# A change to a kernel

A Trainium2 kernel in raw Bass. Each change is traced through the code before it is run; then its result is given, and at the end why.

## The inputs

From the reference program:

~~~python
kernel_name = 'mk_conv_preact_d2_conv_nchw256_f6e5a5'
~~~

The reference program's inputs, by name, type and shape:

~~~text
x: float32 [1, 256, 96, 96]
L0_conv_Wq: float32 [256, 256]
L0_conv_bq: float32 [256]
L0_conv_Wk: float32 [256, 256]
L0_conv_bk: float32 [256]
L0_conv_Wv: float32 [256, 256]
L0_conv_bv: float32 [256]
L1_conv_Wc: float32 [256, 256]
L1_conv_bc: float32 [256]
L1_conv_Woff: float32 [4, 2, 256]
L1_conv_boff: float32 [4, 2]
L1_conv_Wwt: float32 [4, 256]
L1_conv_bwt: float32 [4]
~~~

## The kernel

This version passes the check below. Parts that the changes do not touch are left out, as marked.

~~~python
import itertools
from contextlib import ExitStack
import numpy as np
import concourse.bass as bass
from concourse import mybir
F32 = mybir.dt.float32
BF16 = mybir.dt.bfloat16
F32R = mybir.dt.float32r
U32 = mybir.dt.uint32
ALU = mybir.AluOpType
ACT = mybir.ActivationFunctionType
AX_X = mybir.AxisListType.X
ds = bass.ds
P = 128
C, H, W = 256, 96, 96
HW = H * W
CB = C // P
NT = HW // P
# ... lines 19 to 21 left out
HEADS = 4
# ... lines 23 to 26 left out
CHUNK = 512
NCH = HW // CHUNK
QCH = 768
NQ = HW // QCH
# ... lines 31 to 36 stand in the diff
THIRD = HW // 3
THIRD_TILES = THIRD // P
def bf16_bits(a):
    u = np.ascontiguousarray(a, np.float32).view(np.uint32).astype(np.uint64)
    return ((u + 0x7FFF + ((u >> 16) & 1)) >> 16).astype(np.uint16)
def from_bits(b):
    return (b.astype(np.uint32) << 16).view(np.float32)
def split3(a):
    out = []
    for _ in range(SPLITS):
        out.append(bf16_bits(a.astype(np.float32)))
        a = a - from_bits(out[-1])
    return out
def high_bits(a):
    u = a.astype(np.float32).view(np.uint32).astype(np.uint64)
    return (((u + 0x7FF + ((u >> 12) & 1)) >> 12) << 12).astype(np.uint32).view(np.float32)
def shape_constants():
# ... lines 54 to 67 left out
    ana = np.zeros((P, NT, P), np.uint16)
    ana[:, :, :STACK] = np.stack([b1, b2, b3], 0).reshape(STACK, NT, P).transpose(2, 1, 0)
    high = high_bits(basis)
    syn = np.concatenate([high, (basis - high).astype(np.float32), high])
    sel = np.zeros((STACK, 2, STACK), np.float32)
    for s in range(SPLITS):
        for to in range(3):
            for j in range(n):
                sel[s * ROWS + j, 0, to * ROWS + j] = 2.0 if 2 * n_a <= j < 2 * n_a + 2 * n_p else 1.0
            for j in range(n_a):
                sel[s * ROWS + j, 1, to * ROWS + n_a + j] = 1.0
                sel[s * ROWS + n_a + j, 1, to * ROWS + j] = -1.0
    group = np.zeros((P, P), np.float32)
    for c in range(P):
        group[c, c // PER_GROUP * PER_GROUP:(c // PER_GROUP + 1) * PER_GROUP] = 1.0 / PER_GROUP
    pick = np.zeros((P, 3, P), np.float32)
    for s in range(SPLITS):
        for t in range(3):
            for c in range(P):
                pick[s * BLOCKS + 3 * (3 * c + t) % BLOCKS, t, c] = 1.0
    grid = np.zeros((P, NT, NFLOW), np.float32)
# ... lines 89 to 96 stand in the diff
def build(nc, x, WqT, bq, WvT, bv, WpT, bp, out):
    const = shape_constants()
    k_ = {n: nc.inline_tensor(a, name="const_" + n).ap() for n, a in const.items()}
# ... lines 100 to 102 left out
    with ExitStack() as ctx:
        def sb(name, shape, dt=F32):
            return ctx.enter_context(nc.sbuf_tensor(name, shape, dt))
        def sem(name):
            return ctx.enter_context(nc.semaphore(name))
        ps = ctx.enter_context(nc.psum_tensor("ps", [P, 8, CHUNK], F32))
        xs = sb("xs", [P, CB, HW])
        ident = sb("ident", [P, P])
        identb = sb("identb", [P, P], BF16)
        group = sb("group", [P, P])
# ... lines 113 to 116 left out
        def link(eng, ins):
            linked[0] += 1
            ins.then_inc(link_sem, 1)
            eng.wait_ge(link_sem, linked[0])
# ... lines 121 to 125 left out
        def column(name, n=1):
            if name not in col:
                col[name] = (sum(w for _, w in col.values()), n)
            a, w = col[name]
            return small[:, a:a + w]
        for nme in ("mean", "var", "rstd", "nmr", "mg", "mn", "sc", "bvp", "mean1", "var1", "rstd1", "nmr1"):
            column(nme, CB)
        for nme in ("d", "e", "std", "mx_", "ptp", "rp", "less_mn"):
            column(nme, CB)
        column("eps", 1)
# ... lines 136 to 141 stand in the diff
            v = sb0("v", [P, CB, HW])
            pick_mask = sb0("pick_mask", [P, CB * 2 * P])
            pick = pick_mask[:, 0:3 * P // 2].bitcast(BF16).rearrange("p (t c) -> p t c", t=3)
# ... lines 145 to 152 left out
            sel = late_first[0:STACK, 0:2 * STACK].rearrange("p (a n) -> p a n", a=2)
# ... lines 154 to 158 left out
            def synthesis(n):
                nc.gpsimd.dma_start(syn_ring[n % 2], k_["syn"][:, columns(n)]).then_inc(syn_landed[n % 2], 16)
            with ExitStack() as c1:
                def sb1(name, shape, dt=F32):
                    return c1.enter_context(nc.sbuf_tensor(name, shape, dt))
                ana = sb1("ana", [P, NT, P], BF16)
# ... lines 165 to 181 left out
                bq_landed = sem("bq_landed")
# ... lines 183 to 213 left out
                with nc.Block(no_gpsimd_drain=True) as block:
                    @block.sync
                    def _(sp):
                        for t in range(CB):
                            first = 0
                            for i, n in enumerate(PIECES[t]):
                                here = slice(first * CHUNK, (first + n) * CHUNK)
                                sp.dma_start(xs[:, t, here], x_c[t][:, here]).then_inc(x_landed[t][i], 16)
                                first += n
                            if t == 0:
                                sp.dma_start(group[:, :], k_["group"]).then_inc(c_landed, 16)
                                sp.dma_start(wv[:, :, :], WvT.rearrange("(t p) n -> p t n", p=P)).then_inc(w_landed, 16)
                                sp.dma_start(column("bvp"), bv).then_inc(w_landed, 16)
                        sp.dma_start(ana[:, :, :], k_["ana"].bitcast(BF16)).then_inc(ana_landed, 16)
                        sp.dma_start(identb[:, :], k_["identb"].bitcast(BF16)).then_inc(bq_landed, 16)
                        sp.dma_start(wq[:, :, :], WqT.rearrange("(t p) n -> p t n", p=P)).then_inc(bq_landed, 16)
                        sp.dma_start(wp[:, :, :], WpT.rearrange("(t p) n -> p t n", p=P)).then_inc(bq_landed, 16)
                        sp.dma_start(pick, k_["pick"].bitcast(BF16)).then_inc(bq_landed, 16)
# ... lines 232 to 240 stand in the diff
                        V = nc.vector
                        V.memset(column("one"), 1.0).then_inc(cst_ready, 1)
                        V.memset(column("eps"), EPS).then_inc(cst_ready, 1)
# ... lines 244 to 259 left out
                        def normalise(t):
# ... lines 261 to 271 left out
                            V.tensor_tensor(e, sq, var, ALU.add).then_inc(var_in, 1)
# ... lines 273 to 276 left out
                            V.scalar_tensor_tensor(nmr, mg, -1.0, rstd, ALU.mult, ALU.mult).then_inc(norm_ready, 1)
                            if t == 0:
                                dve.wait_ge(w_landed, 32)
                            V.tensor_scalar(wvs[:, t, :], wv[:, t, :], rstd, None, ALU.mult).then_inc(wvs_ready, 1)
# ... lines 281 to 296 left out
                        V.tensor_tensor(column("bvp"), column("bvp"), ps[:, 7, 4:6], ALU.add).then_inc(bvp_ready, 1)
# ... lines 298 to 321 left out
                        def rounded(n, u):
                            dve.wait_ge(abs_free, n + (CB * NQ + 1))
                            dve.wait_ge(transposed, n + 1)
                            V.tensor_scalar(u_ring[u][:, :], t_ring[u][:, :], ROUND, -ROUND,
                                            ALU.add, ALU.add).then_inc(u_ready, 1)
# ... lines 327 to 339 left out
                    def _(pool):
                        G = nc.gpsimd
                        done = [0]
                        def chain(ins):
# ... lines 344 to 350 stand in the diff
                        chain(G.tensor_copy(bqp[1], bq_rest))
                        chain(G.tensor_tensor(bq_rest, bq_rest, bqp[1], ALU.subtract))
                        chain(G.tensor_copy(bqp[2], bq_rest))
                        for i in range(3):
                            o = bq_row if i else bq_sum
                            chain(G.tensor_scalar(o, bqp[i], column("eye3")[0:3, i:i + 1], 0.0, ALU.mult, ALU.add))
                            if i:
                                chain(G.tensor_tensor(bq_sum if i == 1 else bqs[0:3, :], bq_sum, bq_row, ALU.add))
                        for t in range(CB):
                            chain(G.tensor_scalar(wp[:, t, C:C + 2 * HEADS], wp[:, t, C:C + 2 * HEADS], W / (W - 1.0), 0.0, ALU.mult, ALU.add))
                        for n in range(2):
                            synthesis(n)
                        for t in range(CB):
                            pool.wait_ge(scale_ready, t + 1)
                            with pool.Fori(0, NQ // 2) as j:
                                for u in range(2):
# ... lines 367 to 370 left out
                                    nc.gpsimd.tensor_scalar(t_ring[u][:, :], a_ring[u][:, :], column("less_mn")[:, t:t + 1],
                                                            column("sc")[:, t:t + 1], ALU.add, ALU.mult).then_inc(abs_free, 1)
                    @block.scalar
                    def _(act):
                        S = nc.scalar
# ... lines 376 to 379 left out
                        def absolute(t, j, u):
                            S.activation(a_ring[u][:, :], xs[:, t, ds(j * (2 * QCH) + u * QCH, QCH)], ACT.Abs,
                                         scale=column("rstd")[:, t:t + 1], bias=column("nmr")[:, t:t + 1]).then_inc(abs_ready, 1)
                        def v_out(n, chunk, ob, bank):
                            act.wait_ge(v_psum, n + 1)
                            S.activation(v[:, ob, ds(chunk * CHUNK, CHUNK)], ps[:, bank, :], ACT.Identity,
                                         bias=column("bvp")[:, ob:ob + 1]).then_inc(v_free, 1)
# ... lines 387 to 421 left out
                    def _(pe):
                        T = nc.tensor
# ... lines 424 to 488 left out
                        def four_steps(t, j, last=False):
                            for i in range(4):
# ... lines 491 to 496 left out
                                for k in range(QT):
                                    m = T.matmul(coef_psum(t), ana[:, ds(j * (4 * QT) + (i * QT + k), 1), :]
                                                 .rearrange("p a n -> p (a n)"),
                                                 qt_ring[u][:, k, :], start=False, stop=False, skip_group_check=True)
                                m.then_inc(qt_free, 1)
                        def coef_psum(t):
                            return ps[:, 6, t * P:(t + 1) * P]
# ... lines 504 to 510 stand in the diff
                            with pe.Fori(0, FOURS - (t == CB - 1)) as j:
                                four_steps(t, j)
# ... lines 513 to 515 left out
            with ExitStack() as c3:
# ... lines 517 to 523 left out
                grid = sb0("grid", [P, NT, NFLOW])
                zeros = sb0("zeros", [W, C])[:, :]
                ROUNDS = NCH // 3
                TPC = CHUNK // P
                LAG = 4
# ... lines 529 to 579 left out
                def sb3(name, shape, dt=F32):
                    return c3.enter_context(nc.sbuf_tensor(name, shape, dt))
# ... lines 582 to 584 left out
                PAIRS = NT // 2
# ... lines 586 to 589 left out
                ON_PE = [[(k, q) for k in range(HEADS) for q in range(4) if (k, q) not in mine] for mine in ON_DVE]
                ND = [len(mine) for mine in ON_DVE]
                NP = [len(mine) for mine in ON_PE]
                HALF = 5
                TURNS = []
                for t in range(NT + 1):
                    rest = [(t - 1, n) for n in range(HALF, ND[kind(t - 1)])] if t > 0 else []
                    first = [(t, n) for n in range(HALF)] if t < NT else []
                    both = itertools.zip_longest(rest, first)
                    TURNS.append([a for two in both for a in two if a is not None])
                PLACE = {a: i for i, a in enumerate(itertools.chain(*TURNS))}
                SIZES = [1, 3, 8] + [12] * 5
                MOST = max(SIZES)
                FIRST = [sum(SIZES[:g]) for g in range(len(SIZES))]
                assert sum(SIZES) == NT
                GROUP_OF = [g for g, n in enumerate(SIZES) for _ in range(n)]
                UP_FRONT = 3
                FLOWS_AHEAD = 20
                weights = sb3("weights", [P, NT, HEADS, 4])
                wsum = sb3("wsum", [P, NT])
                index = sb3("index", [P, NT, HEADS], U32)
# ... lines 611 to 617 stand in the diff
                off = sb3("off", [P, MOST, 2 * HEADS])
                row = sb3("row", [P, MOST, HEADS])
                tent = sb3("tent", [P, 2, MOST, 2 * HEADS])
                top = sb3("top", [P, MOST])
                expo = sb3("expo", [P, MOST, HEADS])
                total = sb3("total", [P, MOST])
# ... lines 624 to 630 stand in the diff
                RING = 4
                assert len(places) == DIAGS + RING * HEADS
                def place_of(t, k):
                    return DIAGS + t % RING * HEADS + k
                def use_of(t):
                    return t // RING + 1
                ROLLED = (FIRST[5] - FLOWS_AHEAD) // 2
                NO_FLOWS = (NT - FLOWS_AHEAD) // 2
                assert (ROLLED - FIRST[4] // 2 + FLOWS_AHEAD // 2) % (MOST // 2) == 0 and ROLLED % 2 == 0 and NO_FLOWS % 2 == 0
# ... lines 640 to 646 stand in the diff
                mean1_in = sem("mean1_in")
                mean1_out = sem("mean1_out")
                var1_in = sem("var1_in")
# ... lines 650 to 657 left out
                bias_ready = sem("bias_ready1")
                flow_psum = sem("flow_psum")
                flow_taken = sem("flow_taken")
# ... lines 661 to 664 left out
                expo_in = sem("expo_in")
                expo_out = sem("expo_out")
                weights_ready = sem("weights_ready")
# ... lines 668 to 674 stand in the diff
                sample_ready = sem("sample_ready")
                projected = sem("projected")
                out_ready = sem("out_ready")
                written = sem("written")
# ... lines 679 to 684 stand in the diff
                    return PLACE[t, n] + 1
                def last_of_head(t, k):
                    return max(n for n, (head, _) in enumerate(ON_DVE[kind(t)]) if head == k)
                def diags_by(t):
                    return sum(NP[kind(i)] for i in range(t + 1))
                def used_by(t, k):
                    return t * HEADS + k + 1
                with nc.Block(no_gpsimd_drain=True) as block:
                    @block.sync
                    def _(sp):
                        sp.wait_ge(parts_ready, 2)
                        sp.dma_start(bias_row[:, :], bp.rearrange("(a n) -> a n", a=1).broadcast_to([P, NPROJ])).then_inc(grid_landed, 16)
                        sp.dma_start(grid[:, :, :], k_["grid"]).then_inc(grid_landed, 16)
                        sp.wait_ge(zeros_ready, 1)
                        sp.dma_start(table[0:W, 0:C], zeros).then_inc(edges_stored, 16)
                        sp.dma_start(table[HW:HW + W, C:2 * C], zeros).then_inc(edges_stored, 16)
                        def store(n):
                            u = n % SLOTS
                            for h in range(2):
                                sp.wait_ge(stage_ready, 2 * n + h + 1)
# ... lines 705 to 711 left out
                        for p in range(LAST):
                            sp.wait_ge(out_ready, p + 1)
                            sp.dma_start(out_c[:, :, p * 2 * P:(p + 1) * 2 * P], xs[:, :, p * 2 * P:(p + 1) * 2 * P]) \
                                .then_inc(written, 16)
                        for i in range(2):
                            sp.wait_ge(out_ready, LAST + 1 + i)
                            here = slice((NT - 2 + i) * P, (NT - 1 + i) * P)
                            sp.dma_start(out_c[:, :, here], xs[:, :, here]).then_inc(written, 16)
                        sp.wait_ge(written, 16 * (PAIRS + 1))
                    @block.gpsimd
                    def _(pool):
                        nc.gpsimd.memset(zeros, 0.0).then_inc(zeros_ready, 1)
# ... lines 724 to 731 left out
                        for n in range(NCH + LAG):
# ... lines 733 to 740 left out
                            here = columns(n - LAG)
# ... lines 742 to 747 left out
                        for t in range(NT):
                            if t in FIRST:
                                pool.wait_ge(index_ready, GROUP_OF[t] + 1)
# ... lines 751 to 759 left out
                    def _(dve):
# ... lines 761 to 768 left out
                        def square_sums(n):
                            for cb in range(CB):
# ... lines 771 to 773 left out
                                V.tensor_tensor(s2_ring[n % 2][cb][:, :], sq_ring[cb][:, :], ps[:, 2 * cb + 1, :],
                                                ALU.add).then_inc(s2_ready, 1)
# ... lines 776 to 800 left out
                        def product(n):
# ... lines 802 to 805 left out
                            V.scalar_tensor_tensor(v[:, :, columns(n)], both, 1.0, v[:, :, columns(n)],
                                                   ALU.add, ALU.mult).then_inc(y_ready, 1)
# ... lines 808 to 841 left out
                        V.tensor_tensor(column("e"), column("mean"), mv[:, 1, :], ALU.add).then_inc(var1_in, 1)
                        link(dve, V.tensor_scalar(column("mg"), ps[:, 0, 0:2], -1.0, None, ALU.mult))
                        for t in range(CB):
                            V.tensor_scalar(first_x[:, t, :], xs[:, t, 0:P], column("mg")[:, t:t + 1], None,
                                            ALU.add).then_inc(first_ready, 1)
                        dve.wait_ge(std1_out, 1)
                        link(dve, V.reciprocal(column("rstd1"), column("std")))
                        V.tensor_tensor(wps[:, :, HEADS_COLS], wp[:, :, HEADS_COLS],
                                        column("rstd1")[:, :, None].broadcast_to([P, CB, NFLOW]), ALU.mult).then_inc(wps_ready, 1)
                        dve.wait_ge(wide_ready, 1)
                        for t in range(CB):
                            V.tensor_scalar(mg_wide[:, t, :], ones_row[:, :], column("mg")[:, t:t + 1], None,
                                            ALU.mult).then_inc(wide_ready, 1)
# ... lines 855 to 857 left out
                        def locate(g):
# ... lines 859 to 862 left out
                            V.tensor_tensor(pos[:, r, :], both, grid[:, t0:t0 + n, :], ALU.add).then_inc(flow_taken, 1)
                            dve.wait_ge(flow_taken, g + 1)
                            at = pos[:, r, 0:2 * HEADS]
# ... lines 866 to 871 left out
                            V.tensor_scalar(index[:, t0:t0 + n, :], row[:, r, :], float(W), None, ALU.add).then_inc(index_ready, 1)
                            V.tensor_tensor(off[:, r, :], low[:, r, :], at, ALU.subtract).then_inc(off_ready, 1)
# ... lines 874 to 880 left out
                        def weigh(g):
                            n, t0 = SIZES[g], FIRST[g]
                            r = slice(0, n)
                            dve.wait_ge(expo_out, g + 1)
                            link(dve, V.tensor_reduce(total[:, r], expo[:, r, :], AX_X, ALU.add))
                            link(dve, V.reciprocal(share[:, r], total[:, r]))
                            link(dve, V.tensor_tensor(expo[:, r, :], expo[:, r, :], share[:, r, None].broadcast_to([P, n, HEADS]),
                                                      ALU.mult))
                            dve.wait_ge(tent_ready, g + 1)
                            for i in range(2):
                                ins = V.tensor_tensor(wy[:, i, r, :], pairs_of(tent[:, i, r, :], 1), expo[:, r, :], ALU.mult)
                            link(dve, ins)
                            for i in range(2):
                                for j in range(2):
                                    ins = V.tensor_tensor(weights[:, t0:t0 + n, :, 2 * i + j], pairs_of(tent[:, i, r, :], 0),
                                                          wy[:, j, r, :], ALU.mult)
# ... lines 897 to 902 stand in the diff
                        up_front = FIRST[UP_FRONT]
                        locate(0)
                        soften(0)
                        dve.wait_ge(bias_out, 1)
                        link(dve, shift(SIZES[0], up_front))
# ... lines 908 to 910 left out
                        for t in range(CB):
                            V.tensor_scalar(wps[:, t, 0:C], wp[:, t, 0:C], column("rstd1")[:, t:t + 1], None,
                                            ALU.mult).then_inc(wps_ready, 1)
                        weigh(1)
                        locate(2)
# ... lines 916 to 923 stand in the diff
                            k, q = mine[n]
                            if n == 0 or mine[n - 1][0] != k:
                                dve.wait_ge(landed[place_of(t, k)], 16 * use_of(t))
                            if n == len(mine) - 1:
                                if p >= 2:
                                    dve.wait_ge(turned, p - 1)
# ... lines 930 to 932 left out
                            corner, weight = places[place_of(t, k)][:, q * C:(q + 1) * C], weights[:, t, k, q:q + 1]
                            if n == 0:
                                if p >= 1:
                                    dve.wait_ge(added, added_by(t - 2, ND[kind(t - 2)] - 1))
                                V.tensor_scalar(to, corner, weight, None, ALU.mult).then_inc(added, 1)
                            else:
                                dve.wait_ge(added, added_by(t, n - 1))
                                V.scalar_tensor_tensor(to, corner, weight, ps[:, DVE_SUM, i * C:(i + 1) * C],
                                                       ALU.mult, ALU.add).then_inc(added, 1)
                        def join(t):
# ... lines 943 to 945 left out
                            V.tensor_tensor(sums[p % 2][:, i, :], ps[:, PE_SUM[i], 0:C], sums[p % 2][:, i, :], ALU.add) \
                                .then_inc(joined, 1)
                        def result(p):
                            dve.wait_ge(projected, p + 1)
                            here = xs[:, :, p * 2 * P:(p + 1) * 2 * P]
                            V.tensor_tensor(here, ps[:, PROJECT[p % 2], :].rearrange("p (c n) -> p c n", c=CB), here,
                                            ALU.add).then_inc(out_ready, 1)
                        for p in range(PAIRS):
                            for g in range(UP_FRONT, len(SIZES)):
                                if max(FIRST[g] // 2 - 4, 0) == p:
                                    locate(g)
                                    soften(g)
                            for a in TURNS[2 * p]:
                                add(*a)
                            if p >= 1:
                                join(2 * p - 1)
                            if p == LAST:
                                result(p - 3)
# ... lines 964 to 969 stand in the diff
                            if p == LAST:
                                result(p - 2)
                            elif p >= 3:
                                result(p - 3)
                        for a in TURNS[NT]:
                            add(*a)
                        join(NT - 1)
                        result(LAST - 1)
                        for i in range(2):
                            dve.wait_ge(projected, LAST + 1 + i)
                            here = xs[:, :, (NT - 2 + i) * P:(NT - 1 + i) * P]
                            V.tensor_tensor(here, ps[:, LAST_PROJECT[i], 0:2 * P].rearrange("p (c n) -> p c n", c=CB), here,
                                            ALU.add).then_inc(out_ready, 1)
                    @block.scalar
                    def _(act):
                        S = nc.scalar
                        def v_out(i):
                            chunk, bank = LATE_V[i]
                            act.wait_ge(late_v_psum, i + 1)
                            S.activation(v[:, 1, chunk * CHUNK:(chunk + 1) * CHUNK], ps[:, bank, :], ACT.Identity,
                                         bias=column("bvp")[:, 1:2]).then_inc(late_v_out, 1)
# ... lines 991 to 997 left out
                        def root(n, cb):
                            act.wait_ge(s2_ready, 2 * n + cb + 1)
                            S.activation(s2_ring[n % 2][cb][:, :], s2_ring[n % 2][cb][:, :], ACT.Sqrt).then_inc(root_ready, 1)
# ... lines 1001 to 1004 left out
                        def fill(n):
                            act.wait_ge(max_done, 2 * (n - 1) + 1)
                            S.copy(ps[:, 4, :], bias_q[:, :]).then_inc(bias_filled, 1)
                        def fill_second(n):
                            act.wait_ge(max_done, 2 * n)
                            S.copy(ps[:, 5, :], bias_q[:, :]).then_inc(second_filled, 1)
                        def leave(n, h):
# ... lines 1012 to 1014 left out
                            S.copy(stage[n % SLOTS][h].rearrange("p a c -> p (a c)"), ps[:, 6 + h, :]).then_inc(stage_ready, 1)
                        act.wait_ge(bias_psum, 1)
                        S.copy(bias_q[:, :], ps[:, 1, :]).then_inc(bias_kept, 1)
# ... lines 1018 to 1048 left out
                        S.activation(column("std"), ps[:, 3, 0:2], ACT.Sqrt, bias=column("eps")).then_inc(std1_out, 1)
                        def tents(g):
                            r = slice(0, SIZES[g])
                            act.wait_ge(off_ready, g + 1)
                            if g > 0:
                                act.wait_ge(weights_ready, g)
                            S.activation(tent[:, 0, r, :], off[:, r, :], ACT.Abs).then_inc(dist_ready, 1)
                            S.activation(tent[:, 1, r, :], off[:, r, :], ACT.Abs, bias=column("one")).then_inc(dist_ready, 1)
                            act.wait_ge(expo_in, g + 1)
                            S.activation(expo[:, r, :], expo[:, r, :], ACT.Exp).then_inc(expo_out, 1)
                            act.wait_ge(dist_ready, 2 * g + 2)
                            S.activation(tent[:, :, r, :], tent[:, :, r, :], ACT.Relu, scale=-1.0, bias=column("one")) \
                                .then_inc(tent_ready, 1)
                        def diags(t):
                            if t in FIRST:
                                act.wait_ge(weights_ready, GROUP_OF[t] + 1)
                            if t >= DIAGS:
                                act.wait_ge(used, used_by(t - DIAGS, HEADS - 1))
# ... lines 1067 to 1076 stand in the diff
                                act.wait_ge(projected, p - 1)
                            S.copy(sample[p % 2].rearrange("p c n -> p (c n)"), ps[:, TURNED[p % 2], :]).then_inc(sample_ready, 1)
                        def fetch(p):
                            if p - 2 >= ROLLED:
                                act.wait_ge(flow_psum, 2 * (p - 1) + FLOWS_AHEAD)
                            t = 2 * p + FLOWS_AHEAD
                            S.copy(ahead[p % 2], xs[:, :, t * P:(t + 2) * P]).then_inc(ahead_ready, 1)
                        for g in range(UP_FRONT):
# ... lines 1085 to 1090 stand in the diff
                            for g in range(UP_FRONT, len(SIZES)):
                                if max(FIRST[g] // 2 - 4, 0) == p:
                                    tents(g)
                            if p + 1 < PAIRS:
# ... lines 1095 to 1105 stand in the diff
                                act.wait_ge(projected, LAST - 1)
                            S.copy(sample[LAST % 2][:, :, i * P:(i + 1) * P],
                                   ps[:, LAST_TURNED[i], 0:2 * P].rearrange("p (c n) -> p c n", c=CB)).then_inc(sample_ready, 1)
                    @block.tensor
                    def _(pe):
                        T = nc.tensor
                        def v_unit(i):
# ... lines 1113 to 1115 left out
                            for kb in range(CB):
                                m = T.matmul(ps[:, bank, :], wvs[:, kb, P:2 * P], xs[:, kb, chunk * CHUNK:(chunk + 1) * CHUNK],
                                             start=kb == 0, stop=kb == CB - 1)
                            m.then_inc(late_v_psum, 1)
                        def bias_rows(bank):
                            return T.matmul(ps[:, bank, :].rearrange("p (a c) -> p a c", a=2), ones[:, :],
                                            bqs[:, None, :].broadcast_to([P, 2, C]), start=True, stop=True)
# ... lines 1123 to 1155 left out
                        def spread(n):
# ... lines 1157 to 1165 left out
                            T.matmul(ps[:, spread_bank(n), :], pick[:, n % 3, :], mask, start=True, stop=True).then_inc(mask_psum, 1)
                        def turn(n):
                            pe.wait_ge(x1_ready, 2 * n + 2)
                            for h in range(2):
# ... lines 1170 to 1173 left out
                                for a in range(2):
                                    for cb in range(CB):
                                        at = chunk_of(n) * CHUNK + (2 * h + a) * P
# ... lines 1177 to 1216 left out
                        T.matmul(ps[:, 3, 0:2], group[:, :], column("e"), start=True, stop=True).then_inc(var1_out, 1)
# ... lines 1218 to 1251 left out
                        NP_PAIR = NP[0] + NP[1]
                        def combine(at, u, i, of=(0, 1), first=False):
                            mine = ON_PE[of[i]]
                            pe.wait_ge(diag_ready, at(NP_PAIR, sum(NP[o] for o in of[:i + 1])))
                            if not first:
                                pe.wait_ge(joined, at(2, i - 1))
                            for n, (k, q) in enumerate(mine):
                                a = place_of(2 * u + i, k)
                                if n == 0 or mine[n - 1][0] != k:
                                    pe.wait_ge(landed[a], at(8, 16 - 8 * u))
                                m = T.matmul(ps[:, PE_SUM[i], 0:C], diag[2 * u + i][n], places[a][:, q * C:(q + 1) * C],
# ... lines 1263 to 1272 stand in the diff
                                    m = T.transpose(ps[:, TURNED[u], a:a + P], sums[u][:, i, cb * P:(cb + 1) * P], ident[:, :])
                            m.then_inc(turned, 1)
                        def project(at, u, full=True):
# ... lines 1276 to 1298 stand in the diff
                            m.then_inc(turned, 1)
                        def last_project(i):
# ... lines 1301 to 1307 stand in the diff
                                o = ps[:, LAST_PROJECT[i], cb * P:(cb + 1) * P]
# ... lines 1309 to 1315 stand in the diff
                            return nc.Fori(0, n, engines=bass.OrderedEngineSet([engine]), head_slot={engine: 0})
# ... lines 1317 to 1330 stand in the diff
                            one_pair(pair(p), p % 2, lambda: [flows(t) for t in more_flows], p)
                            flowed = more_flows.stop
                        with block_loop((NO_FLOWS - ROLLED) // (MOST // 2)) as turn_of_group:
                            with pe.Fori(0, MOST // 4) as two:
                                for u in range(2):
                                    def at(a, b):
                                        return turn_of_group * (a * MOST // 2) + two * (2 * a) + (a * (ROLLED + u) + b)
                                    def later_flows():
                                        if u == 0:
                                            pe.wait_ge(flow_taken, turn_of_group + 5)
                                        pe.wait_ge(ahead_ready, at(1, 1 - ROLLED))
# ... lines 1342 to 1344 left out
                                    one_pair(at, u, later_flows)
                        with block_loop((LAST - 1 - NO_FLOWS) // 2) as two:
                            for u in range(2):
                                def at(a, b):
                                    return two * (2 * a) + (a * (NO_FLOWS + u) + b)
                                one_pair(at, u, lambda: None)
                        now = pair(LAST - 1)
                        one_pair(now, 0, lambda: project(back(now, 2), 0))
# ... lines 1353 to 1358 stand in the diff
                        project(back(now, 1), 0)
                        last_project(0)
                        last_transpose(1)
                        last_project(1)
def kernel(**inputs):
# ... lines 1364 to 1366 left out
    g = {n: np.asarray(a) for n, a in inputs.items()}
    laid = {
        "x": g["x"],
        "WqT": g["L0_conv_Wq"].T, "bq": g["L0_conv_bq"],
        "WvT": g["L0_conv_Wv"].T, "bv": g["L0_conv_bv"].reshape(CB, P).T,
        "WpT": np.concatenate([g["L1_conv_Wc"], g["L1_conv_Woff"].reshape(2 * HEADS, C), g["L1_conv_Wwt"]]).T,
        "bp": np.concatenate([g["L1_conv_bc"], g["L1_conv_boff"].reshape(-1), g["L1_conv_bwt"]]),
# ... lines 1374 to 1385 left out
~~~

## The check

Each version is built for the chip and then run in the instruction-level simulator with its race detector on. The run must end, and the outputs must be finite and agree with the reference within bounds. A version can fail by a data race, a semaphore race, a deadlock, NaN or inf, wrong values, a read of memory that it has not written, or a refusal by the build. The simulator fills memory that was never written with NaN and refuses most reads of bytes that still belong to an earlier tile.

## Change 1, to the kernel above

~~~diff
--- before.py
+++ after.py
@@ -31,6 +31,7 @@
 QT = QCH // P
 CUT = int(0.05 * (H // 2))
 SPLITS = 3
+CROSS = SPLITS * SPLITS
 ROWS = 32
 STACK = SPLITS * ROWS
 BLOCKS = 8
@@ -89,8 +90,11 @@
     gx, gy = xx.reshape(NT, P).T, yy.reshape(NT, P).T
     grid[..., 0:2 * HEADS:2] = (gx * (W / (W - 1.0)) - 0.5)[:, :, None]
     grid[..., 1:2 * HEADS:2] = (gy * (H / (H - 1.0)) - 0.5)[:, :, None]
+    less = np.zeros((CROSS, 2), np.float32)
+    for j in range(CROSS):
+        less[j] = -float(j % SPLITS >= 1), -float(j % SPLITS >= 2)
     return {
-        "ana": ana, "syn": syn, "sel": sel, "group": group,
+        "less": less, "ana": ana, "syn": syn, "sel": sel, "group": group,
         "pick": bf16_bits(pick), "grid": grid,
         "ident": np.eye(P, dtype=np.float32), "identb": bf16_bits(np.eye(P)),
     }
@@ -136,6 +140,7 @@
         column("mv", 2 * CB)
         column("one", 1)
         column("eye3", 3)
+        column("less", 2)
         with ExitStack() as c0:
             def sb0(name, shape, dt=F32):
                 return c0.enter_context(nc.sbuf_tensor(name, shape, dt))
@@ -232,9 +237,10 @@
                         for r in range(3):
                             sp.dma_start(bq3[r:r + 1, :], bq.rearrange("(a n) -> a n", a=1)).then_inc(bq_landed, 16)
                         sp.dma_start(column("eye3")[0:3, :], k_["ident"][0:3, 0:3]).then_inc(bq_landed, 16)
+                        sp.dma_start(column("less")[0:CROSS, :], k_["less"]).then_inc(bq_landed, 16)
                         sp.dma_start(ident[:, :], k_["ident"]).then_inc(bq_landed, 16)
                         sp.dma_start(sel, k_["sel"]).then_inc(sel_landed, 16)
-                        sp.wait_ge(bq_landed, 16 * 9)
+                        sp.wait_ge(bq_landed, 16 * 10)
                         sp.wait_ge(ana_landed, 16)
                     @block.vector
                     def _(dve):
@@ -344,7 +350,7 @@
                             done[0] += 1
                             ins.then_inc(bias_step, 1)
                             pool.wait_ge(bias_step, done[0])
-                        pool.wait_ge(bq_landed, 16 * 9)
+                        pool.wait_ge(bq_landed, 16 * 10)
                         pool.wait_ge(cst_ready, 5)
                         chain(G.tensor_copy(bqp[0], bq3[:, :]))
                         chain(G.tensor_tensor(bq_rest, bq3[:, :], bqp[0], ALU.subtract))
@@ -504,7 +510,7 @@
                         def nothing(t, start):
                             T.matmul(coef_psum(t), mask[:, 0:P], mask[:, 0:P], start=start, stop=not start, skip_group_check=True)
                         pe.wait_ge(cst_ready, 5)
-                        pe.wait_ge(bq_landed, 16 * 9)
+                        pe.wait_ge(bq_landed, 16 * 10)
                         turn(0, 0)
                         for t in range(CB):
                             nothing(t, True)
@@ -611,7 +617,7 @@
                 wps = sb3("wps", [P, CB, NPROJ])
                 mg_wide = sb3("mg_wide", [P, CB, P])
                 first_x = late_first[:, :].rearrange("p (c n) -> p c n", c=CB)
-                bias = sb3("bias", [P, C])
+                bias_rest = sb3("bias_rest", [CROSS, C])
                 pos = sb3("pos", [P, MOST, NFLOW])
                 low = sb3("low", [P, MOST, 2 * HEADS])
                 base = sb3("base", [P, MOST, 2 * HEADS])
@@ -624,7 +630,7 @@
                 share = sb3("share", [P, MOST])
                 wy = sb3("wy", [P, 2, MOST, HEADS])
                 DIAGS = 4
-                assert max(NP) < 8
+                assert max(NP) <= 8
                 v_flat = v[:, :, :].rearrange("p c n -> p (c n)")
                 places = [v_flat[:, i * QUAD:(i + 1) * QUAD] for i in range(CB * HW // QUAD)]
                 places += [stage_all[:, i, :] for i in range(2)]
@@ -640,7 +646,11 @@
                 ahead = [sb3(f"ahead{i}", [P, CB, 2 * P])[:, :, :] for i in range(2)]
                 ahead_ready = sem("ahead_ready")
                 diag = [[a[:, n * P:(n + 1) * P] for n in range(max(NP))] for a in places[:DIAGS]]
-                diag_sum = [a[:, 7 * P:8 * P] for a in places[:DIAGS]]
+                part9 = sb3("part9", [P, NT, CROSS], BF16)
+                rest = sb3("rest", [P, FIRST[UP_FRONT]])
+                wsum_in = [sb3(f"wsum_in{i}", [P, 2, CROSS], BF16) for i in range(2)]
+                rows = [sb3(f"rows{i}", [CROSS, 2 * P], BF16) for i in range(2)]
+                bias9 = sb3("bias9", [CROSS, C], BF16)
                 sums = [wq[:, :, :], wvs[:, :, :]]
                 sample = [pick_mask[:, :].rearrange("p (c n) -> p c n", c=CB), sb3("sample1", [P, CB, 2 * P])[:, :, :]]
                 grid_landed = sem("grid_landed")
@@ -668,7 +678,10 @@
                 landed = {i: sem(f"landed{i}") for i in range(DIAGS, len(places))}
                 added = sem("added")
                 diag_ready = sem("diag_ready")
-                sum_ready = sem("sum_ready")
+                wsum_split = sem("wsum_split")
+                wsum_in_ready = sem("wsum_in_ready")
+                rows_turned = sem("rows_turned")
+                rows_kept = sem("rows_kept")
                 used = sem("used")
                 joined = sem("joined")
                 turned = sem("turned")
@@ -679,6 +692,8 @@
                 PE_SUM, DVE_SUM, TURNED, PROJECT = (0, 1), 2, (3, 4), (5, 6)
                 LAST = PAIRS - 1
                 LAST_TURNED, LAST_PROJECT = (TURNED[LAST % 2], PE_SUM[0]), (PROJECT[LAST % 2], 7)
+                def rows_psum(u):
+                    return ps[0:CROSS, TURNED[u], 0:P].bitcast(BF16)
                 def flow_bank(g):
                     return (1, 4, 5)[g] if g < UP_FRONT else 7
                 def added_by(t, n):
@@ -897,6 +912,26 @@
                             link(dve, ins)
                             V.tensor_reduce(wsum[:, t0:t0 + n], weights[:, t0:t0 + n, :, :].rearrange("p t k q -> p t (k q)"),
                                             AX_X, ALU.add).then_inc(weights_ready, 1)
+                        def split_sums(a, b):
+                            n = b - a
+                            whole = wsum[:, a:b]
+                            for s in range(SPLITS):
+                                here = part9[:, a:b, s * SPLITS:(s + 1) * SPLITS]
+                                to_three = V.tensor_copy(here, whole[:, :, None].broadcast_to([P, n, SPLITS]))
+                                if s == SPLITS - 1:
+                                    to_three.then_inc(wsum_split, 1)
+                                else:
+                                    link(dve, to_three)
+                                    link(dve, V.tensor_tensor(rest[:, 0:n], whole, here[:, :, 0], ALU.subtract))
+                                    whole = rest[:, 0:n]
+                        def split_bias():
+                            whole = ps[0:CROSS, 3, 0:C]
+                            for s in range(2):
+                                link(dve, V.tensor_copy(bias9[:, :], whole))
+                                link(dve, V.scalar_tensor_tensor(bias_rest[:, :], bias9[:, :], column("less")[0:CROSS, s:s + 1],
+                                                                 whole, ALU.mult, ALU.add))
+                                whole = bias_rest[:, :]
+                            V.tensor_copy(bias9[:, :], whole).then_inc(bias_ready, 1)
                         to_all = ps[:, 2, None, HEADS_COLS]
                         def shift(a, b):
                             return V.tensor_tensor(grid[:, a:b, :], to_all.broadcast_to([P, b - a, NFLOW]), grid[:, a:b, :], ALU.add)
@@ -916,8 +951,10 @@
                         soften(2)
                         weigh(2)
                         dve.wait_ge(bias_out, 2)
-                        V.tensor_copy(bias[:, :], ps[:, 3, 0:C]).then_inc(bias_ready, 1)
                         link(dve, shift(up_front, NT))
+                        dve.wait_ge(weights_ready, UP_FRONT)
+                        split_sums(0, up_front)
+                        split_bias()
                         def add(t, n):
                             p, i = t // 2, t % 2
                             mine = ON_DVE[kind(t)]
@@ -964,6 +1001,8 @@
                             for g in range(UP_FRONT, len(SIZES)):
                                 if FIRST[g] // 2 - 3 == p:
                                     weigh(g)
+                                    dve.wait_ge(weights_ready, g + 1)
+                                    split_sums(FIRST[g], FIRST[g] + SIZES[g])
                             for a in TURNS[2 * p + 1]:
                                 add(*a)
                             join(2 * p)
@@ -1067,10 +1106,19 @@
                             for n, (k, q) in enumerate(ON_PE[kind(t)]):
                                 S.activation(diag[t % DIAGS][n], ident[:, :], ACT.Copy, scale=weights[:, t, k, q:q + 1]) \
                                     .then_inc(diag_ready, 1)
-                        def diag_sums(t):
-                            if t >= DIAGS:
-                                act.wait_ge(projected, (t - DIAGS) // 2 + 1)
-                            S.activation(diag_sum[t % DIAGS], ident[:, :], ACT.Copy, scale=wsum[:, t:t + 1]).then_inc(sum_ready, 1)
+                        def hand_sums(p):
+                            g = GROUP_OF[2 * p]
+                            if 2 * p in FIRST:
+                                act.wait_ge(wsum_split, max(g - UP_FRONT + 2, 1))
+                            S.copy(wsum_in[p % 2][:, :, :], part9[:, 2 * p:2 * p + 2, :]).then_inc(wsum_in_ready, 1)
+                        def keep_rows(p):
+                            if p >= 1:
+                                act.wait_ge(turned, p)
+                            else:
+                                act.wait_ge(rows_turned, 1)
+                            if p >= 2:
+                                act.wait_ge(projected, p - 1)
+                            S.copy(rows[p % 2][:, :], rows_psum(p % 2)).then_inc(rows_kept, 1)
                         def keep(p):
                             act.wait_ge(turned, p + 1)
                             if p >= 2:
@@ -1085,6 +1133,7 @@
                             tents(g)
                             if g < 2:
                                 diags(g)
+                        hand_sums(0)
                         for p in range(PAIRS):
                             if ROLLED <= p + 1 < NO_FLOWS:
                                 fetch(p + 1)
@@ -1095,11 +1144,12 @@
                                 for t in range(2 * p + 2, 2 * p + 4):
                                     diags(t)
                             if p >= 1:
+                                keep_rows(p - 1)
+                            if p + 1 < PAIRS:
+                                hand_sums(p + 1)
+                            if p >= 1:
                                 keep(p - 1)
-                                for t in range(2 * p - 2, 2 * p):
-                                    diag_sums(t)
-                        for t in range(NT - 2, NT):
-                            diag_sums(t)
+                        keep_rows(LAST)
                         for i in range(2):
                             act.wait_ge(turned, LAST + 1 + i)
                             if i == 0:
@@ -1263,10 +1313,19 @@
                                              start=n == 0, stop=n == len(mine) - 1)
                                 if n == len(mine) - 1 or mine[n + 1][0] != k:
                                     m.then_inc(used, 1)
-                        def transpose(at, u, full=True):
+                        def turn_sums(at, u, p=None):
+                            if p == 0:
+                                pe.wait_ge(bias_ready, 1)
+                            pe.wait_ge(wsum_in_ready, at(1, 1))
+                            if p is None or p >= 2:
+                                pe.wait_ge(sample_ready, at(1, -1))
+                            for i in range(2):
+                                m = T.transpose(rows_psum(u)[:, i * P:(i + 1) * P], wsum_in[u][:, i, :], identb[:, :])
+                            if p == 0:
+                                m.then_inc(rows_turned, 1)
+                        def transpose(at, u):
+                            pe.wait_ge(rows_kept, at(1, 1))
                             pe.wait_ge(joined, at(2, 2))
-                            if full:
-                                pe.wait_ge(sample_ready, at(1, -1))
                             for i in range(2):
                                 for cb in range(CB):
                                     a = cb * 2 * P + i * P
@@ -1276,23 +1335,20 @@
                             pe.wait_ge(sample_ready, at(1, 1))
                             if full:
                                 pe.wait_ge(out_ready, at(1, -1))
-                            pe.wait_ge(sum_ready, at(2, 2))
                             for cb in range(CB):
                                 o = ps[:, PROJECT[u], cb * 2 * P:(cb + 1) * 2 * P]
                                 for kb in range(CB):
                                     T.matmul(o, wps[:, kb, cb * P:(cb + 1) * P], sample[u][:, kb, :], start=kb == 0, stop=False)
-                                for i in range(2):
-                                    m = T.matmul(o[:, i * P:(i + 1) * P], bias[:, cb * P:(cb + 1) * P],
-                                                 diag_sum[2 * u + i], start=False, stop=i == 1)
+                                m = T.matmul(o, bias9[:, cb * P:(cb + 1) * P], rows[u][:, :], start=False, stop=True)
                             m.then_inc(projected, 1)
                         def pair(p):
                             return lambda a, b: a * p + b
                         def back(at, n):
                             return lambda a, b: at(a, b - a * n)
                         def last_transpose(i):
+                            if i == 0:
+                                pe.wait_ge(rows_kept, PAIRS)
                             pe.wait_ge(joined, NT - 1 + i)
-                            if i == 0:
-                                pe.wait_ge(sample_ready, LAST - 1)
                             for cb in range(CB):
                                 m = T.transpose(ps[:, LAST_TURNED[i], cb * P:(cb + 1) * P], sums[LAST % 2][:, i, cb * P:(cb + 1) * P],
                                                 ident[:, :])
@@ -1301,7 +1357,6 @@
                             pe.wait_ge(sample_ready, LAST + 1 + i)
                             if i == 0:
                                 pe.wait_ge(out_ready, LAST - 1)
-                                pe.wait_ge(sum_ready, NT)
                             else:
                                 pe.wait_ge(flow_taken, len(SIZES))
                             for cb in range(CB):
@@ -1309,7 +1364,7 @@
                                 for kb in range(CB):
                                     T.matmul(o, wps[:, kb, cb * P:(cb + 1) * P], sample[LAST % 2][:, kb, i * P:(i + 1) * P],
                                              start=kb == 0, stop=False)
-                                m = T.matmul(o, bias[:, cb * P:(cb + 1) * P], diag_sum[(NT - 2 + i) % DIAGS], start=False, stop=True)
+                                m = T.matmul(o, bias9[:, cb * P:(cb + 1) * P], rows[LAST % 2][:, i * P:(i + 1) * P], start=False, stop=True)
                             m.then_inc(projected, 1)
                         def block_loop(n):
                             engine = mybir.EngineType.PE
@@ -1317,14 +1372,13 @@
                         def one_pair(at, u, make_flows, p=None):
                             early_on = p is not None and p < 5
                             combine(at, u, 0, first=p == 0)
-                            if p == 3:
-                                pe.wait_ge(bias_ready, 1)
                             if p is None or p >= 3:
                                 project(back(at, 3), 1 - u, full=not early_on)
                             combine(at, u, 1, first=p == 0)
                             make_flows()
+                            turn_sums(at, u, p)
                             if p is None or p >= 1:
-                                transpose(back(at, 1), 1 - u, full=not (p is not None and p < 3))
+                                transpose(back(at, 1), 1 - u)
                         flowed = FIRST[UP_FRONT]
                         for p in range(ROLLED):
                             more_flows = range(flowed, flowed + 6 if p < 2 else 2 * p + FLOWS_AHEAD + 2)
@@ -1353,6 +1407,7 @@
                         now = pair(LAST)
                         combine(now, 1, 0, (2, 3))
                         project(back(now, 2), 1)
+                        turn_sums(now, 1)
                         transpose(back(now, 1), 0)
                         combine(now, 1, 1, (2, 3))
                         last_transpose(0)
~~~

### Trace

1. Hunks in order.
- `CROSS = 9`; constant `less` [9,2]; column `less` (2 wide).
- One more DMA on `bq_landed`; three waits go from 16*9 to 16*10.
- `bias` [P,256] becomes `bias_rest` [9,256]; the assert becomes `max(NP) <= 8`.
- `diag_sum` goes; `part9`, `rest`, `wsum_in`, `rows` and `bias9` arrive.
- `sum_ready` becomes `wsum_split`, `wsum_in_ready`, `rows_turned`, `rows_kept`; `rows_psum(u)` lies in banks 3/4.
- DVE gains `split_sums` and `split_bias`; ACT gains `hand_sums` and `keep_rows` and loses `diag_sums`.
- PE gains `turn_sums`; `transpose`, `project`, `last_transpose`, `last_project` and `one_pair` change.

2. Does 16*10 match? Increments: `identb`, `wq`, `wp`, `pick` (4), three `bq3` rows (7), `eye3` (8), `less` (9), `ident` (10). Before it was 9. The sync queue waits for 160 before the first block ends, so `less` is landed before DVE uses it in the second block.

3. Does column `less` fit in `small`? Widths: 12*2 + 7*2 + 1 + 4 + 1 + 3 = 47, now 49. The width of `small` is in left-out lines, so this cannot be settled from print. It remains a residual risk.

4. Arithmetic of `split_sums`. `here = part9[:, a:b, 3s:3s+3]` gets bf16 of the current remainder three times; `rest` = whole minus `here[:, :, 0]`. So j = 3s+r holds weight part s. `rest` has FIRST[3] = 12 columns and n is at most 12. Each read-after-write goes through `link`, and `wsum` itself is covered by `dve.wait_ge(weights_ready, ...)` (3 up front, g+1 later). The final copy reads `rest`; the next group overwrites it only after a linked first copy, later on the same FIFO engine.

5. Arithmetic of `split_bias`, rows r = j%3. s=0: `bias9` = b1, `bias_rest` = whole - b1 for r>=1, whole for r=0. s=1: `bias9` = b1 / b2 / b2; the remainder loses b2 only for r=2. Last copy: b1, b2, b3. Summed over s and r, weight parts times bias parts gives the product. Each step except the last is linked, and the last increments `bias_ready`. Operands: one PSUM input, a [9,1] scalar, all starting at partition 0; legal on DVE.
Are all rows of bank 3 equal? The old code multiplied row n of `bias` by pixel n's weight, and the bias does not depend on the pixel, so rows 0..8 hold the same values.

6. The transpose operand. `wsum_in[u][:, i, :]` is [128,9] bf16, with identb [128,128], out [9,128] bf16 at bf16 columns 0 or 128 of `ps[0:9, bank, 0:128]`. The output dtype equals the input dtype. The Trainium skill's PSUM page says a 2-byte transpose writes pairs as words and lands right at unit step with even aligned runs; 128 elements starting at byte 0 or 256 meet that. It does not accumulate, and nothing in the pair loop accumulates in banks 3/4. `identb` is an outer allocation and still holds its data.

7. Are banks 3 and 4 free at their new first uses? Bank 3: `turn_sums` at p=0 waits `bias_ready` 1, after DVE's bank 3 reads. Bank 4 is now first written at p=1 rather than p=2, while `flow_bank(1)` = 4 held group 1's flows. DVE reads those in `locate(1)`, which must precede `soften(2)` and `split_bias` in DVE's queue for the group order; PE passed `bias_ready` at p=0. Exact placement of group 1 is in left-out lines, but `weigh(1)` is printed before `split_bias` and needs its outputs.

8. Reuse of a bank. PE pair p: `turn_sums(p)` waits `sample_ready` p-1, which `keep(p-2)` gives; that is the last reader of bank TURNED[p%2]. Then rows are kept, and `transpose(p)` waits `rows_kept` p+1. The removed sample wait of `transpose(p)` (value p-1) is thus taken over by `turn_sums(p)`, including in loops with p=None. For p=0,1 there was no earlier sample.

9. When may ACT read `rows_psum`? `keep_rows(p)` waits `turned` p, incremented by `transpose(p-1)`, issued after `turn_sums(p)` on PE. The TensorE page says matmuls complete in program order, so that increment covers the row transposes. p=0 has its own `rows_turned`.

10. Buffers. `hand_sums(p+1)` overwrites `wsum_in[(p+1)%2]`, last read by `turn_sums(p-1)`; the preceding `keep_rows(p-1)` waited for that. At p=0 `hand_sums(1)` is that slot's first use. `keep_rows(q)` overwrites `rows[q%2]`, last read by `project(q-2)`, whose count is q-1: `act.wait_ge(projected, p - 1)` matches.

11. Values of `wsum_split`. `2p in FIRST` with FIRST = 0,1,4,12,24,36,48,60: p=0 and p=2 give 1, p=6 (g=3) gives 2, p=30 (g=7) gives 6. DVE emits one up front and one per g=3..7, total 6. `split_sums(0,12)` covers tiles 0..11.

12. Can it hang at the start? ACT stops at `hand_sums(0)` after tents 0..2 and diags 0,1. DVE reaches `split_sums` after `weigh(2)` (needs tents 2, already issued) and `bias_out` 2, a value from PE work left out but previously required before any `add`. PE pair 0 needs diag 0,1, then `bias_ready` and `wsum_in_ready` 1. No cycle shows.

13. Middle, p=10: PE needs `wsum_in_ready` 11 from ACT iteration 9, whose `keep_rows(8)` needs `turned` 8 (PE pair 8) and `projected` 7 (project 6, PE pair 9, before its turn). `transpose(9)` needs `rows_kept` 10 from ACT iteration 10: `keep_rows(9)` needs `turned` 9 and `projected` 8 (project 7 in PE pair 10, before `transpose(9)`). DVE's `result` comes after `join(2p-1)`, so `joined` 20 arrives. At p=6, `weigh(3)` ran at DVE p=3.

14. End: PAIRS=36, LAST=35. PE pair 34 does project 31 and 32, turn 34, transpose 33. Pair 35 does project 33 (count 34), turn 35 (needs sample 34, wsum 36), transpose 34 (`rows_kept` 35). ACT's `keep_rows(35)` needs `turned` 35 and `projected` 34: both met. `last_transpose(0)` waits `rows_kept` 36, then overwrites bank 4. Loop trips: ROLLED=8, 3*3*2 = 18 to 26, 4*2 = 8 to 34; complete.

15. The new matmul: lhsT `bias9[:, 128 cols]` [9,128], rhs `rows[u]` [9,256], both bf16, accumulating fp32 into `o` after the `wps` group with start=False. `o` is 256 columns, the same range as the starting matmul. `bias9` is ordered by `bias_ready` at p=0, `rows` by `rows_kept` in the pair's transpose.

16. Space: bias swaps evenly; new is 1296+48+72+1024+512 = 2952 bytes per partition before padding. The total cannot be formed from print. Three more semaphores net. Diags at index 7 would end at 8*P = 1024 = the four-corner slot, so the relaxed assert is sound.

17. Weighing: every printed order closes. The riskiest new access is the row transpose into a TURNED bank shared with the samples, closed by `pe.wait_ge(sample_ready, at(1, -1))` and `pe.wait_ge(rows_kept, at(1, 1))`. Left open are the width of `small` and the space total. The forecast is a pass.

Verdict before the run: it passes the check (chance of passing: 83 in 100).

### Result

The version passed the check.

## Why change 1 passed

A near version failed with a data race:

~~~text
PsumBankConflict: PSUM bank conflict (core 0): DVE READ(ps) and the earlier PE WRITE(ps) both use PSUM bank 7, partitions 0-31, and nothing orders them: the earlier instruction is PE instruction #916 and engine DVE is only synchronized with PE instructions through #914.
Prior Instruction I-7893 :  PE Matmult out=[dt.bfloat16@ps_set+7808:[[8192, 9], [1, 128]]] in=[dt.bfloat16@identb_set:[[128, 128], [1, 128]], dt.bfloat16@wsum_in0_set+9:[[18, 128], [1, 9]]] start_tensor_calc=True stop_tensor_calc=True is_transpose=True tile_size=(128, 32) tile_position=(0, 0) 
[cut]
~~~

From that version to this one (the hunks that bear on the fault; 5 others are left out):

~~~diff
--- before.py
+++ after.py
@@ -692,5 +694,5 @@
                 LAST_TURNED, LAST_PROJECT = (TURNED[LAST % 2], PE_SUM[0]), (PROJECT[LAST % 2], 7)
                 def rows_psum(u):
-                    return ps[0:CROSS, 7, (2 + u) * P:(3 + u) * P].bitcast(BF16)
+                    return ps[0:CROSS, TURNED[u], 0:P].bitcast(BF16)
                 def flow_bank(g):
                     return (1, 4, 5)[g] if g < UP_FRONT else 7
@@ -1110,9 +1112,16 @@
                                 act.wait_ge(wsum_split, max(g - UP_FRONT + 2, 1))
                             S.copy(wsum_in[p % 2][:, :, :], part9[:, 2 * p:2 * p + 2, :]).then_inc(wsum_in_ready, 1)
+                        def keep_rows(p):
+                            if p >= 1:
+                                act.wait_ge(turned, p)
+                            else:
+                                act.wait_ge(rows_turned, 1)
+                            if p >= 2:
+                                act.wait_ge(projected, p - 1)
+                            S.copy(rows[p % 2][:, :], rows_psum(p % 2)).then_inc(rows_kept, 1)
                         def keep(p):
                             act.wait_ge(turned, p + 1)
                             if p >= 2:
                                 act.wait_ge(projected, p - 1)
-                            S.copy(rows[p % 2][:, :], rows_psum(p % 2))
                             S.copy(sample[p % 2].rearrange("p c n -> p (c n)"), ps[:, TURNED[p % 2], :]).then_inc(sample_ready, 1)
                         def fetch(p):
@@ -1134,12 +1144,15 @@
                                 for t in range(2 * p + 2, 2 * p + 4):
                                     diags(t)
-                            hand_sums(p)
+                            if p >= 1:
+                                keep_rows(p - 1)
+                            if p + 1 < PAIRS:
+                                hand_sums(p + 1)
                             if p >= 1:
                                 keep(p - 1)
+                        keep_rows(LAST)
                         for i in range(2):
                             act.wait_ge(turned, LAST + 1 + i)
                             if i == 0:
                                 act.wait_ge(projected, LAST - 1)
-                                S.copy(rows[LAST % 2][:, :], rows_psum(LAST % 2))
                             S.copy(sample[LAST % 2][:, :, i * P:(i + 1) * P],
                                    ps[:, LAST_TURNED[i], 0:2 * P].rearrange("p (c n) -> p c n", c=CB)).then_inc(sample_ready, 1)
@@ -1301,12 +1314,16 @@
                                 if n == len(mine) - 1 or mine[n + 1][0] != k:
                                     m.then_inc(used, 1)
-                        def turn_sums(u):
+                        def turn_sums(at, u, p=None):
+                            if p == 0:
+                                pe.wait_ge(bias_ready, 1)
+                            pe.wait_ge(wsum_in_ready, at(1, 1))
+                            if p is None or p >= 2:
+                                pe.wait_ge(sample_ready, at(1, -1))
                             for i in range(2):
-                                T.transpose(rows_psum(u)[:, i * P:(i + 1) * P], wsum_in[u][:, i, :], identb[:, :])
-                        def transpose(at, u, full=True):
-                            if full:
-                                pe.wait_ge(sample_ready, at(1, -1))
-                            pe.wait_ge(wsum_in_ready, at(1, 1))
-                            turn_sums(u)
+                                m = T.transpose(rows_psum(u)[:, i * P:(i + 1) * P], wsum_in[u][:, i, :], identb[:, :])
+                            if p == 0:
+                                m.then_inc(rows_turned, 1)
+                        def transpose(at, u):
+                            pe.wait_ge(rows_kept, at(1, 1))
                             pe.wait_ge(joined, at(2, 2))
                             for i in range(2):
~~~

The row transposes share PSUM with other work, so bank choice is where this could most easily have broken. The deciding line is `return ps[0:CROSS, TURNED[u], 0:P].bitcast(BF16)`. Banks 3 and 4 are read in the pair loop by ACT only (`keep_rows`, `keep`). From pair 2 on, PE waits `sample_ready` `at(1, -1)` before writing the rows (pair 0 waits `bias_ready`, and pairs 0 and 1 have no earlier sample in the bank), and `pe.wait_ge(rows_kept, at(1, 1))` before `transpose` writes over them.

The near version used `ps[0:CROSS, 7, (2 + u) * P:(3 + u) * P]`. `flow_bank` gives bank 7 for every later group, and DVE reads those flows. The blamed write at `ps_set+7808` is bank 7, u=0, i=1: 7*1024 + 2*256 + 128. It is PE #916, while DVE was synchronised only through #914. The DVE read is not named; it is likely the flow read in `locate`. Disjoint columns do not help: the message's rule is bank and partitions, and the Trainium skill's PSUM page says engines meeting in one bank and quadrant collide, even at disjoint columns. In the near version nothing held DVE's read back from the transpose.

Moving to the TURNED banks in turn needs `keep_rows` split from `keep`, because `transpose` overwrites the same columns. Omitting that split is not run.

On a chip. No chip run of this version is shown, and a pass in the simulator leaves that open.

The trace in hindsight. Steps 8 and 9 decided it: the TURNED bank's last reader is released by `sample_ready` p-1, and `keep_rows` is ordered by `turned` p. Bank 7, the near version's fault, is not discussed, though steps 7 and 8 cover the banks now used. Step 3 (width of `small`) and step 16 (space total) were left open; the pass settles both for the build. Steps 7 and 12 rest partly on left-out lines, the place of `locate(1)` and the source of `bias_out` 2; the pass shows no race or hang there in the simulator. Step 5's equal rows in bank 3 were inferred from the old diagonal product, and the accepted values agree.

To carry over. When a change adds a PE write to a PSUM bank, list every engine that reads or writes that bank in the same phase, whatever the columns, and find the wait that orders each one. If the bank is shared in turn, check that the earlier contents are copied out before the next write.
